# A change to a kernel

A Trainium2 kernel in Tile for eight cores. Each change is traced through the code before it is run; then its result is given, and at the end why.

## The inputs

From the reference program:

~~~python
kernel_name = 'mk_recurrent_d1_jaxref_r4_e9a0b2'
~~~

The reference program's inputs, by name, type and shape, before any split over the cores:

~~~text
L0_attn_x: bfloat16 [4, 1024, 256]
L0_attn_W_in: bfloat16 [8, 1024, 256]
L0_attn_conv_w: bfloat16 [8, 512, 4]
L0_attn_conv_b: bfloat16 [8, 512]
L0_attn_W_x: bfloat16 [8, 48, 512]
L0_attn_W_dt: bfloat16 [8, 512, 16]
L0_attn_b_dt: bfloat16 [8, 512]
L0_attn_A_log: bfloat16 [8, 512, 16]
L0_attn_D_par: bfloat16 [8, 512]
L0_attn_W_out: bfloat16 [8, 256, 512]
L0_ffn_Wr: bfloat16 [256, 8]
L0_ffn_W1: bfloat16 [8, 256, 1024]
L0_ffn_b1: bfloat16 [8, 1024]
L0_ffn_W2: bfloat16 [8, 1024, 256]
L0_ffn_b2: bfloat16 [8, 256]
~~~

## The kernel

This version passes the check below.

~~~python
from collections import deque
from contextlib import ExitStack
from concourse import mybir, bass
from concourse.libnrt import get_dma_mask_from_physical, logical_to_physical_core_id, PhysicalAddress
from concourse.masks import make_identity
BF = mybir.dt.bfloat16
F = mybir.dt.float32
ACT = mybir.ActivationFunctionType
OP = mybir.AluOpType
POOL = mybir.EngineType.Pool
DEPTH, T, TC, NCH = 8, 1024, 512, 2
NS = 16
FMAX = 3.4028234663852886e38
LIM = 1048576.0
XLIM = 1e24
MANUAL = {mybir.EngineType.Activation, mybir.EngineType.PE, mybir.EngineType.DVE}
def input_shard_spec():
    row = ("core_a", "core_b")
    return {
        "L0_attn_x": (row, None, None),
        "L0_attn_conv_w": (None, "hbm", None),
        "L0_attn_conv_b": (None, "hbm"),
        "L0_attn_W_dt": (None, "hbm", None),
        "L0_attn_b_dt": (None, "hbm"),
        "L0_attn_A_log": (None, "hbm", None),
        "L0_attn_D_par": (None, "hbm"),
    }
def kernel(tc, ins, outs):
    nc = tc.nc
    V, S, G, PE, SY = nc.vector, nc.scalar, nc.gpsimd, nc.tensor, nc.sync
    I = {k[3:]: v for k, v in ins.items()}
    I = {k.replace("attn_", "").replace("ffn_", ""): v for k, v in I.items()}
    out = outs[0]
    hs = SY.partition_id() % 2
    hv = V.partition_id() % 2
    with ExitStack() as st:
        cst = st.enter_context(tc.sbuf_pool(name="cst", bufs=1))
        dram = st.enter_context(tc.tile_pool(name="dr", bufs=1, space=bass.MemoryType.DRAM))
        ps = st.enter_context(tc.psum_pool(name="ps", bufs=3))
        psb = st.enter_context(tc.psum_pool(name="psb", bufs=3))
        psy = st.enter_context(tc.psum_pool(name="psy", bufs=1))
        def cl_tile(shape, dt, name):
            return ps.tile(shape, dt, name=name, tag="cl")
        idb = cst.tile([128, 128], BF, name="idb")
        make_identity(nc, idb[:])
        idf = cst.tile([128, 128], F, name="idf")
        make_identity(nc, idf[:])
        onec = cst.tile([128, 1], BF, name="onec")
        V.memset(onec[:], 1.0)
        ones = cst.tile([1, 128], BF, name="ones")
        V.memset(ones[:], 1.0)
        pown = cst.tile([1, NCH, TC], F, name="pown")
        ppar = cst.tile([1, NCH, TC], F, name="ppar")
        x32 = cst.tile([128, 2, T], F, name="x32")
        xb = cst.tile([128, 2, 3 + T], BF, name="xb")
        xto = cst.tile([128, 4, 256], BF, name="xto")
        gate = cst.tile([128, 4, 256], BF, name="gate")
        acc = cst.tile([128, 4, 256], F, name="acc")
        xob = cst.tile([128, 2, 4, 128], BF, name="xob")
        oh = cst.tile([128, 4, 8], F, name="oh")
        b1c = cst.tile([128, 8, 8], F, name="b1c")
        ur = cst.tile([128, NCH, 2, TC], BF, name="ur")
        yr = cst.tile([128, NCH, 2, TC], BF, name="yr")
        dB_d = [dram.tile([128 * 8193], BF, name=f"dB_d{i}") for i in range(2)]
        C_d = [dram.tile([16, TC], BF, name=f"C_d{i}") for i in range(2)]
        every = cst.tile([128, 8, 512], BF, name="every")
        every0 = dram.tile([8, 128, 512], BF, name="every0")
        def full(d, r):
            return d[0:128 * r].rearrange("(k r) -> k r", r=r)
        def diag(d, r):
            return d[:].rearrange("(k r) -> k r", r=r + 1)[:, 0:r].rearrange("k (n m) -> k n m", m=128)[:, :, 0]
        rt = st.enter_context(tc.sbuf_pool(name="rt", bufs=1))
        wt = st.enter_context(tc.sbuf_pool(name="wt", bufs=2))
        w1p = st.enter_context(tc.sbuf_pool(name="w1p", bufs=1))
        wt3 = st.enter_context(tc.sbuf_pool(name="wt3", bufs=3))
        cc = st.enter_context(tc.collective(replica_groups=[list(range(8))], shared_outs=[ur[:], yr[:], every[:], every0[:], ppar[:]], sems=8))
        def exchange(dst, src, sem):
            for arm in tc.SwitchCoreId([POOL], n=128):
                pd = logical_to_physical_core_id(arm.logical ^ 1, 0, trn_type="TRN2")
                mask = get_dma_mask_from_physical(arm.pa.phys, pd)
                pa = PhysicalAddress.from_phys(pd)
                cc.remote_dma(dst, src, remote_sem=sem, pid=pa.pnc, routing_id=pa.rid, dma_engine_mask=mask)
            cc.wait_inc(sem, bin(mask).count("1"), acquire=[dst])
        def prep_load(l):
            wi = w1p.tile([128, 4, 256], BF, name="wi")
            for j in range(2):
                SY.dma_start(wi[:, j, :], I["W_in"][l, bass.ds(hs * 256 + j * 128, 128), :])
                SY.dma_start(wi[:, 2 + j, :], I["W_in"][l, bass.ds(hs * 256 + 512 + j * 128, 128), :])
            cw = w1p.tile([128, 2, 4], BF, name="cw")
            SY.dma_start(cw[:], I["conv_w"][l].rearrange("(b p) r -> p b r", p=128))
            al = w1p.tile([128, 2, 16], BF, name="al")
            SY.dma_start(al[:], I["A_log"][l].rearrange("(b p) r -> p b r", p=128))
            vec = w1p.tile([128, 3, 2], BF, name="vec")
            for j, nm in enumerate(("conv_b", "b_dt", "D_par")):
                SY.dma_start(vec[:, j, :], I[nm][l].rearrange("(b p) -> p b", p=128))
            wd = w1p.tile([128, 2, 16], BF, name="wd")
            SY.dma_start(wd[:], I["W_dt"][l].rearrange("(b p) r -> p b r", p=128))
            wo = w1p.tile([128, 2, 2, 256], BF, name="wo")
            wx = w1p.tile([48, 2, 256], BF, name="wx")
            for s in range(2):
                off = hs * 256 if s == 0 else hs * (-256) + 256
                SY.dma_start(wx[:, s, :], I["W_x"][l, :, bass.ds(off, 256)])
                for db in range(2):
                    SY.dma_start(wo[:, db, s, :], I["W_out"][l, db * 128:(db + 1) * 128, bass.ds(off, 256)])
            return wi, cw, al, vec, wd, wo, wx
        def prep(l, W, loads):
            wi, cw, al, vec, wd, wo, wx = loads
            bias = wt.tile([128, 2, 2], F, name="bias")
            G.tensor_copy(bias[:], vec[:, 0:2, :])
            W["bias"] = bias
            dcw = w1p.tile([128, 8, 128], BF, name="dcw")
            for b in range(2):
                G.tensor_tensor(dcw[:, 4 * b:4 * b + 4], idb[:].unsqueeze(1).to_broadcast([128, 4, 128]), cw[:, b, :].unsqueeze(2).to_broadcast([128, 4, 128]), OP.mult)
            A = wt.tile([128, 2, NS], F, name="A")
            S.activation(A[:], al[:], ACT.Exp)
            G.tensor_scalar(A[:], A[:], -1.0, None, OP.mult)
            W["A"] = A
            dD = wt3.tile([128, 2, 128], BF, name="dD")
            G.tensor_tensor(dD[:], idb[:].unsqueeze(1).to_broadcast([128, 2, 128]), vec[:, 2, :].unsqueeze(2).to_broadcast([128, 2, 128]), OP.mult)
            W["dD"] = dD
            yield 1
            wxt = wt.tile([128, 4, 49], BF, name="wxt")
            V.memset(wxt[:, :, 48:49], 1.0)
            p = cl_tile([128, 4, 48], BF, "p_wx")
            for q in range(4):
                PE.transpose(p[:, q, :], wx[:, q // 2, (q % 2) * 128:(q % 2 + 1) * 128], idb[0:48, 0:48])
            S.activation(wxt[:, :, 0:48], p[:], ACT.Copy)
            W["wxt"] = wxt
            yield 1
            wdt = wt.tile([16, 2, 128], BF, name="wdt")
            p = cl_tile([16, 2, 128], BF, "p_wd")
            for cb in range(2):
                PE.transpose(p[:, cb, :], wd[:, cb, :], idb[:])
            S.activation(wdt[:], p[:], ACT.Copy)
            W["wdt"] = wdt
            yield 1
            wz = wt.tile([128, 2, 2, 128], BF, name="wz")
            p = cl_tile([128, 2, 2, 128], BF, "p_wz")
            for db in range(2):
                for cb in range(2):
                    PE.transpose(p[:, db, cb, :], wi[:, 2 + cb, db * 128:(db + 1) * 128], idb[:])
            S.activation(wz[:], p[:], ACT.Copy)
            W["wz"] = wz
            yield 1
            wk = wt.tile([128, 2, 2, 4, 128], BF, name="wk")
            for db in range(2):
                for cb in range(2):
                    p = cl_tile([128, 4, 128], F, "p_wk")
                    for k in range(4):
                        PE.matmul(p[:, k, :], wi[:, cb, db * 128:(db + 1) * 128], dcw[:, cb * 4 + k, :], start=True, stop=True)
                    S.activation(wk[:, db, cb], p[:], ACT.Copy)
                    yield 1
            W["wk"] = wk
            wot = wt3.tile([128, 4, 2, 128], BF, name="wot")
            p = cl_tile([128, 4, 2, 128], BF, "p_wo")
            for q in range(4):
                for db in range(2):
                    PE.transpose(p[:, q, db, :], wo[:, db, q // 2, (q % 2) * 128:(q % 2 + 1) * 128], idb[:])
                if q == 1:
                    yield 1
            S.activation(wot[:], p[:], ACT.Copy)
            W["wot"] = wot
            yield 1
        def router():
            xo32 = rt.tile([128, 2, 4, 128], F, name="xo32")
            for db in range(2):
                V.tensor_copy(xo32[:, db].rearrange("p (c b) k -> p c b k", b=2), x32[:, db, :].rearrange("p (c h k b) -> p c h b k", h=2, k=128, b=2)[:, :, bass.ds(hv, 1), :, :].squeeze(2))
            G.tensor_copy(xob[:], xo32[:])
            wr32 = rt.tile([128, 2, 8], F, name="wr32")
            V.tensor_copy(wr32[:], wr[:])
            pl = cl_tile([128, 4, 8], F, "pl")
            for c in range(4):
                for db in range(2):
                    PE.matmul(pl[:, c, :], xo32[:, db, c, :], wr32[:, db, :], start=(db == 0), stop=(db == 1))
            lg = rt.tile([128, 4, 8], F, name="lg")
            V.tensor_copy(lg[:], pl[:])
            mx = rt.tile([128, 4], F, name="mx")
            V.reduce_max(mx[:], lg[:], axis=mybir.AxisListType.X)
            mxb = mx[:].unsqueeze(2).to_broadcast([128, 4, 8])
            yield 1
            sh = rt.tile([128, 4, 8], F, name="sh")
            V.tensor_tensor(sh[:], lg[:], mxb, OP.subtract)
            S.activation(sh[:], sh[:], ACT.Exp)
            sm = rt.tile([128, 4], F, name="sm")
            V.reduce_sum(sm[:], sh[:], axis=mybir.AxisListType.X)
            pm = rt.tile([128, 4], F, name="pm")
            V.reciprocal(pm[:], sm[:])
            rank = rt.tile([128, 4, 8], F, name="rank")
            for e in range(8):
                V.memset(rank[:, :, e], float(8 - e))
            V.tensor_tensor(oh[:], lg[:], mxb, OP.is_ge)
            V.tensor_tensor(oh[:], oh[:], rank[:], OP.mult)
            V.reduce_max(mx[:], oh[:], axis=mybir.AxisListType.X)
            V.tensor_tensor(oh[:], oh[:], mxb, OP.is_equal)
            V.tensor_tensor(oh[:], oh[:], pm[:].unsqueeze(2).to_broadcast([128, 4, 8]), OP.mult)
            yield 1
            pb = cl_tile([128, 8, 8], BF, "pb")
            for fb in range(8):
                PE.transpose(pb[:, fb, :], b1r[:, fb * 128:(fb + 1) * 128], idb[0:8, 0:8])
            V.tensor_copy(b1c[:], pb[:])
            yield 1
        with ExitStack() as s1:
            p1 = s1.enter_context(tc.sbuf_pool(name="p1", bufs=1))
            xt = p1.tile([128, 8, 256], BF, name="xt")
            for q in range(2):
                SY.dma_start(xt[:, 4 * q:4 * q + 4, :], I["x"][0].rearrange("(t p) d -> p t d", p=128)[:, 4 * q:4 * q + 4, :])
            loads0 = prep_load(0)
            for c in range(NCH):
                SY.dma_start(xto[:, 2 * c:2 * c + 2, :], I["x"][0, bass.ds(hs * 256 + c * TC, 256), :].rearrange("(p b) d -> p b d", b=2))
            wr = rt.tile([128, 2, 8], BF, name="wr")
            SY.dma_start(wr[:], I["Wr"][:, :].rearrange("(b p) e -> p b e", p=128))
            b1r = rt.tile([8, 1024], BF, name="b1r")
            SY.dma_start(b1r[:], I["b1"][:, :])
            z = p1.tile([128, 4096], BF, name="zeros")
            G.memset(z[:], 0.0)
            for d in dB_d:
                for hh in range(2):
                    SY.dma_start(full(d, 8192)[:, hh * 4096:(hh + 1) * 4096], z[:])
            st6 = p1.tile([128, 8, 6], F, name="st6")
            mv = p1.tile([128, 8, 2], F, name="mv")
            for t in range(8):
                V.bn_stats(st6[:, t, :], xt[:, t, :])
                V.bn_aggr(mv[:, t, :], st6[:, t, :])
            rstd = p1.tile([128, 8], F, name="rstd")
            V.tensor_scalar(rstd[:], mv[:, :, 1], 1e-5, None, OP.add)
            S.activation(rstd[:], rstd[:], ACT.Ln)
            S.activation(rstd[:], rstd[:], ACT.Exp, scale=-0.5)
            xn = p1.tile([128, 8, 256], F, name="xn")
            for t in range(8):
                V.tensor_scalar(xn[:, t, :], xt[:, t, :], mv[:, t, 0:1], rstd[:, t:t + 1], OP.subtract, OP.mult)
            V.memset(xb[:, :, 0:3], 0.0)
            for q in range(2):
                for db in range(2):
                    pt = cl_tile([128, 512], F, "pt")
                    for j in range(4):
                        PE.transpose(pt[:, j * 128:(j + 1) * 128], xn[:, 4 * q + j, db * 128:(db + 1) * 128], idf[:])
                    S.activation(xb[:, db, 3 + q * 512:3 + (q + 1) * 512], pt[:], ACT.Copy)
                    V.tensor_copy(x32[:, db, q * 512:(q + 1) * 512], pt[:])
            Ws = {0: {}}
            for _ in prep(0, Ws[0], loads0):
                pass
        apool = st.enter_context(tc.sbuf_pool(name="apool", bufs=7))
        hpool = st.enter_context(tc.sbuf_pool(name="hpool", bufs=7))
        ctp = st.enter_context(tc.sbuf_pool(name="ctp", bufs=5))
        qp = st.enter_context(tc.sbuf_pool(name="qp", bufs=3))
        cl = st.enter_context(tc.sbuf_pool(name="cl", bufs=2))
        c1 = st.enter_context(tc.sbuf_pool(name="c1", bufs=1))
        def pre(l, c, W, R):
            i = l * NCH + c
            t0 = c * TC
            R["W"] = W
            u = cl.tile([128, 2, TC], BF, name="u")
            px = [cl_tile([128, TC], F, f"px{cb}") for cb in range(2)]
            for db in range(2):
                for cb in range(2):
                    for k in range(4):
                        PE.matmul(px[cb][:], W["wk"][:, db, cb, k, :], xb[:, db, t0 + k:t0 + k + TC], start=(k == 0 and db == 0), stop=(k == 3 and db == 1))
                    if db == 0 or cb == 0:
                        yield 1
            zs = cl.tile([128, 2, TC], BF, name="zs")
            pz = [cl_tile([128, TC], F, f"pz{cb}") for cb in range(2)]
            for cb in range(2):
                S.activation(u[:, cb], px[cb][:], ACT.Silu, bias=W["bias"][:, 0, cb:cb + 1])
            hold[0] = 1
            for cb in range(2):
                for db in range(2):
                    PE.matmul(pz[cb][:], W["wz"][:, db, cb, :], xb[:, db, 3 + t0:3 + t0 + TC], start=(db == 0), stop=(db == 1))
                if cb == 0:
                    yield 3
            for cb in range(2):
                S.activation(zs[:, cb], pz[cb][:], ACT.Silu)
            hold[0] = 0
            yield 2
            V.tensor_scalar(u[:], u[:], LIM, None, OP.min)
            exchange(ur[:, c], u[:], cc.sems[c])
            R["u"], R["zs"] = u, zs
            yield 6
            us = [u[:, 0, :], u[:, 1, :], ur[:, c, 0, :], ur[:, c, 1, :]]
            pd = cl_tile([49, TC], F, "pd")
            for q in range(4):
                PE.matmul(pd[:], W["wxt"][:, q, :], us[q], start=(q == 0), stop=(q == 3))
            xd = cl.tile([49, TC], BF, name="xd")
            R["xd"] = xd
            pbt = cl_tile([128, 4, NS], F, "pbt")
            for kb in range(4):
                for q in range(4):
                    PE.matmul(pbt[:, kb, :], us[q][:, kb * 128:(kb + 1) * 128], W["wxt"][:, q, 16:32], start=(q == 0), stop=(q == 3))
                if kb == 1:
                    yield 1
            V.tensor_scalar(xd[:], pd[:], LIM, -LIM, OP.min, OP.max)
            cd, dd = C_d[i % 2], dB_d[i % 2]
            SY.dma_start(cd[:], xd[32:48, :])
            yield 1
            bt = c1.tile([128, 4, NS], BF, name="bt")
            V.tensor_scalar(bt[:], pbt[:], LIM, -LIM, OP.min, OP.max)
            SY.dma_start(diag(dd, 8192), bt[:].rearrange("p b n -> p (b n)"))
            dl = cl.tile([128, 2, TC], BF, name="dl")
            pdt = [cl_tile([128, TC], F, f"pdt{cb}") for cb in range(2)]
            for cb in range(2):
                PE.matmul(pdt[cb][:], W["wdt"][:, cb, :], xd[0:16, :], start=True, stop=True)
            for cb in range(2):
                S.activation(dl[:, cb], pdt[cb][:], ACT.Softplus, bias=W["bias"][:, 1, cb:cb + 1])
            yield 1
            R["dB"] = []
            R["cb"] = []
            for q in range(4):
                dB = qp.tile([128, 4, 4, 128], BF, name="dB")
                if i == 0 and q == 0:
                    V.tensor_tensor(dB[:], idb[:].unsqueeze(1).unsqueeze(1).to_broadcast([128, 4, 4, 128]), bt[:, :, 0:4].unsqueeze(3).to_broadcast([128, 4, 4, 128]), OP.mult)
                else:
                    SY.dma_start(dB[:], full(dd, 8192).rearrange("p (b n m) -> p b n m", n=16, m=128)[:, :, 4 * q:4 * q + 4, :])
                R["dB"].append(dB)
                ct = qp.tile([128, 4, TC], BF, name="cbt")
                SY.dma_start(ct[:], cd[4 * q:4 * q + 4, :].unsqueeze(0).to_broadcast([128, 4, TC]))
                R["cb"].append(ct)
            yield 6
            du = c1.tile([128, 2, TC], BF, name="du")
            V.tensor_tensor(du[:], dl[:], u[:], OP.mult)
            R["dl"] = dl
            yield 1
            pT = cl_tile([128, 2, 4, 128], BF, "pT")
            for cb in range(2):
                for kb in range(4):
                    PE.transpose(pT[:, cb, kb, :], du[:, cb, kb * 128:(kb + 1) * 128], idb[:])
            duT = cl.tile([128, 2, 4, 128], BF, name="duT")
            S.activation(duT[:], pT[:], ACT.Copy)
            R["duT"] = duT
            yield 1
        def mass(l, c, R):
            xa = c1.tile([49, TC], BF, name="xa")
            S.activation(xa[:], R["xd"][:], ACT.Abs)
            yield 1
            pm_ = cl_tile([1, TC], F, "pmass")
            for cb in range(2):
                PE.matmul(pm_[:], onec[:], R["zs"][:, cb, :], start=(cb == 0), stop=False)
            PE.matmul(pm_[:], onec[0:49], xa[:], start=False, stop=True)
            yield 2
            if l == 0:
                S.activation(pown[:, c, :], pm_[:], ACT.Copy)
            else:
                ms = c1.tile([1, TC], F, name="ms")
                S.activation(ms[:], pm_[:], ACT.Copy)
                G.tensor_tensor(pown[:, c, :], pown[:, c, :], ms[:], OP.add)
            if l == DEPTH - 1:
                exchange(ppar[:, c], pown[:, c], cc.sems[6 + c])
            yield 1
        def post(l, c, R):
            W, py = R["W"], R["py"]
            xf = c1.tile([128, 2, 2, 128], F, name="xf")
            t0 = c * TC
            yg = c1.tile([128, 2, TC], BF, name="yg")
            for cb in range(2):
                V.scalar_tensor_tensor(yg[:, cb], R["zs"][:, cb], LIM, py[:, cb], OP.min, OP.mult)
            exchange(yr[:, c], yg[:], cc.sems[2 + c])
            yield 7
            ys = [yg[:, 0, :], yg[:, 1, :], yr[:, c, 0, :], yr[:, c, 1, :]]
            po = [cl_tile([128, TC], F, f"po{db}") for db in range(2)]
            for db in range(3):
                if db < 2:
                    for q in range(4):
                        PE.matmul(po[db][:], W["wot"][:, q, db, :], ys[q], start=(q == 0), stop=(q == 3))
                if db > 0 and l == DEPTH - 1:
                    own = "p (h k b) -> p h b k"
                    V.tensor_tensor(xf[:, db - 1].unsqueeze(1), po[db - 1][:].rearrange(own, h=2, b=2)[:, bass.ds(hv, 1)], x32[:, db - 1, t0:t0 + TC].rearrange(own, h=2, b=2)[:, bass.ds(hv, 1)], OP.add)
                elif db > 0:
                    V.tensor_tensor(x32[:, db - 1, t0:t0 + TC], po[db - 1][:], x32[:, db - 1, t0:t0 + TC], OP.add)
                    V.tensor_scalar(xb[:, db - 1, 3 + t0:3 + t0 + TC], x32[:, db - 1, t0:t0 + TC], XLIM, -XLIM, OP.min, OP.max)
                yield 1
            if l == DEPTH - 1:
                yield from final(c, xf)
        def moe_load(e):
            w1 = c1.tile([128, 2, 1024], BF, name="w1")
            w2 = c1.tile([128, 8, 256], BF, name="w2")
            b2 = c1.tile([1, 256], BF, name="b2")
            SY.dma_start(w1[:], I["W1"][e].rearrange("(b p) f -> p b f", p=128))
            SY.dma_start(w2[:], I["W2"][e].rearrange("(b p) f -> p b f", p=128))
            SY.dma_start(b2[:], I["b2"][e:e + 1, :])
            return w1, w2, b2
        def moe(e, loads):
            w1, w2, b2 = loads
            h = c1.tile([128, 8, 512], BF, name="h")
            for fb in range(8):
                ph = cl_tile([128, 512], F, "ph")
                for db in range(2):
                    PE.matmul(ph[:], w1[:, db, fb * 128:(fb + 1) * 128], xob[:, db].rearrange("p c k -> p (c k)"), start=(db == 0), stop=(db == 1))
                S.activation(h[:, fb, :], ph[:], ACT.Gelu, bias=b1c[:, fb, e:e + 1])
                hold[0] = 1 if fb < 7 else 0
                yield 1
            for c in range(4):
                po = cl_tile([128, 256], F, "po")
                for fb in range(8):
                    PE.matmul(po[:], h[:, fb, c * 128:(c + 1) * 128], w2[:, fb, :], start=(fb == 0), stop=False)
                    if fb == 3:
                        yield 1
                PE.matmul(po[:], ones[:], b2[:], start=False, stop=True)
                yield 1
                if e == 0:
                    V.tensor_scalar(acc[:, c, :], po[:], oh[:, c, e:e + 1], None, OP.mult)
                else:
                    V.scalar_tensor_tensor(acc[:, c, :], po[:], oh[:, c, e:e + 1], acc[:, c, :], OP.mult, OP.add)
                yield 1
            if e == 7:
                S.activation(gate[:], acc[:], ACT.Silu)
        def keep(c):
            init = 0.0 if c == 0 else pown[:, c - 1, TC - 1:TC]
            V.tensor_tensor_scan(pown[:, c, :], pown[:, c, :], ppar[:, c, :], init, OP.max, OP.max)
            ok = c1.tile([1, 2, 128], BF, name="ok")
            V.tensor_scalar(ok[:].unsqueeze(1), pown[:, c, :].rearrange("p (h k b) -> p h b k", h=2, b=2)[:, bass.ds(hv, 1), :, :], 0.99 * LIM, None, OP.is_lt)
            yield 1
            pk = cl_tile([128, 2], F, "pk")
            for b in range(2):
                PE.matmul(pk[:, b:b + 1], ok[:, b, :], onec[0:1], start=True, stop=True)
            yield 2
            kp = c1.tile([128, 2], F, name="kp")
            V.tensor_copy(kp[:], pk[:])
            for b in range(2):
                V.tensor_scalar(gate[:, 2 * c + b, :], gate[:, 2 * c + b, :], kp[:, b:b + 1], None, OP.mult)
            yield 1
        def final(c, xf):
            t0 = c * TC
            pf = cl_tile([128, 2, 256], F, "pf")
            for b in range(2):
                for db in range(2):
                    PE.transpose(pf[:, b, db * 128:(db + 1) * 128], xf[:, db, b, :], idf[:])
            yield 2
            s = c1.tile([128, 2, 256], F, name="sfin")
            o = c1.tile([128, 2, 256], BF, name="o")
            for b in range(2):
                V.scalar_tensor_tensor(s[:, b], pf[:, b], FMAX, gate[:, 2 * c + b, :], OP.min, OP.mult)
                V.scalar_tensor_tensor(o[:, b], s[:, b], -FMAX, xto[:, 2 * c + b, :], OP.max, OP.add)
            ev = every[:] if c else every0[:].rearrange("r p f -> p r f")
            inc = cc.remote_dma_broadcast_einops(ev, o[:].rearrange("p b d -> p (b d)"), remote_sem=cc.sems[4 + c], repeat="R p f -> S p R f")
            cc.wait_inc(cc.sems[4 + c], inc, acquire=[ev])
            for b in range(4):
                (SY if b % 2 == 0 else S).dma_start(out[b, t0:t0 + TC, :].rearrange("(r p b) d -> p r (b d)", r=2, b=2), ev[:, 2 * b:2 * b + 2])
            yield 1
        hold = [0]
        class Side:
            def __init__(self, *gens):
                self.q, self.wait = deque(gens), 0
            def step(self):
                if self.wait > 0:
                    self.wait -= 1
                    return False
                while self.q:
                    d = next(self.q[0], None)
                    if d is None:
                        self.q.popleft()
                        continue
                    self.wait = d - 1
                    return True
                return False
            def drain(self):
                while self.q:
                    self.wait = 0
                    self.step()
        n = DEPTH * NCH
        LA, LAG, LB, NSTEP = 12, 6, 1, 32
        Rs = {0: {}}
        order = [(q, cb, j) for q in range(4) for cb in range(2) for j in range(4)]
        def emit_exp(i, s):
            R = Rs[i]
            q, cb, j = order[s]
            if j % 2 == 0:
                R.setdefault("a", {})[s // 2] = apool.tile([128, 2, TC], F, name="a")
            S.activation(R["a"][s // 2][:, j % 2, :], R["dl"][:, cb, :], ACT.Exp, scale=R["W"]["A"][:, cb, 4 * q + j:4 * q + j + 1])
        def emit_b(i, s):
            R = Rs[i]
            q, cb, j = order[s]
            bp = psb.tile([128, TC], F, name="bp")
            for kb in range(4):
                PE.matmul(bp[:, kb * 128:(kb + 1) * 128], R["duT"][:, cb, kb, :], R["dB"][q][:, kb, j, :], start=True, stop=True)
            R.setdefault("bs", {})[s] = bp
        def emit_y(i, s):
            R = Rs[i]
            q, cb, j = order[s]
            if s == 0:
                R["py"] = psy.tile([128, 2, TC], F, name="py")
            py = R["py"]
            if q == 0 and j == 0:
                PE.matmul(py[:, cb, :], R["W"]["dD"][:, cb, :], R["u"][:, cb, :], start=True, stop=False)
            PE.matmul(py[:, cb, :], idb[:], R["ct"].pop(s), start=False, stop=(q == 3 and j == 3))
        with tc.manual_schedule(engines=MANUAL):
            Side(pre(0, 0, Ws[0], Rs[0])).drain()
            exp_at, y_q = [0, 0], deque()
            hc = ml = None
            ploads = prep_load(1)
            b_at = [0, 0]
            moe_at = {2 * e + 1: e for e in range(7)} | {14: 7}
            def advance_exp(i, s, most):
                while most > 0:
                    ei, es = exp_at
                    if ei >= n or ei * NSTEP + es > i * NSTEP + s + LA or ei not in Rs or "dl" not in Rs[ei]:
                        return
                    emit_exp(ei, es)
                    es += 1
                    exp_at[:] = [ei, es] if es < NSTEP else [ei + 1, 0]
                    most -= 1
            def advance_b(i, s):
                while b_at[0] * NSTEP + b_at[1] <= i * NSTEP + s + LB:
                    bi, bs = b_at
                    if bi >= n or bi not in Rs or "duT" not in Rs[bi]:
                        return
                    emit_b(bi, bs)
                    bs += 1
                    b_at[:] = [bi, bs] if bs < NSTEP else [bi + 1, 0]
            for i in range(n):
                l, c = divmod(i, NCH)
                chain, fill = [], []
                fill.append(mass(l, c, Rs[i]))
                if i > 0:
                    def late(i=i):
                        yield 2 * LAG
                        while any(a == i - 1 for a, _ in y_q):
                            yield 1
                        yield from post(*divmod(i - 1, NCH), Rs[i - 1])
                    chain.append(late())
                if i == 0:
                    fill.append(router())
                if c == 0 and l + 1 < DEPTH:
                    Ws[l + 1] = {}
                    fill.insert(0, prep(l + 1, Ws[l + 1], ploads))
                elif c == 1 and l + 2 < DEPTH:
                    ploads = prep_load(l + 2)
                if i + 1 in moe_at:
                    ml = moe_load(moe_at[i + 1])
                if i in moe_at:
                    fill.insert(0, moe(moe_at[i], mloads))
                mloads = ml
                if i + 1 < n:
                    ln, cn = divmod(i + 1, NCH)
                    Rs[i + 1] = {}
                    chain.append(pre(ln, cn, Ws[ln], Rs[i + 1]))
                if i == n - 1:
                    fill += [keep(0), keep(1)]
                chain, fill = Side(*chain), Side(*fill)
                if i == 0:
                    chain.wait = fill.wait = 12
                    advance_exp(0, 0, LA)
                new = cl.tile([128, 2, NS], F, name="hc")
                for s in range(NSTEP):
                    q, cb, j = order[s]
                    if not hold[0]:
                        advance_exp(i, s, 3 if s == 0 and i == 0 else 2)
                    while exp_at[0] < i or exp_at[0] == i and exp_at[1] <= s:
                        advance_exp(i, s, 1)
                    if s == NSTEP - 1:
                        chain.drain()
                        fill.drain()
                    R = Rs[i]
                    advance_b(i, s)
                    busy = s < NSTEP - 1 and chain.step()
                    if j % 2 == 0:
                        H = hpool.tile([128, 2, TC], BF, name="H")
                    init = 0.0 if c == 0 else hc[:, cb, 4 * q + j:4 * q + j + 1]
                    V.tensor_tensor_scan(H[:, j % 2, :], R["a"][s // 2][:, j % 2, :], R["bs"].pop(s)[:], init, OP.mult, OP.add)
                    if j % 2 == 1:
                        R["a"].pop(s // 2)
                        if c < NCH - 1:
                            G.tensor_copy(new[:, cb, 4 * q + j - 1:4 * q + j + 1], H[:, :, TC - 1])
                        ct = ctp.tile([128, 2, TC], BF, name="ct")
                        (V if i == n - 1 and s >= NSTEP - 3 else G).tensor_tensor(ct[:], H[:], R["cb"][q][:, j - 1:j + 1, :], OP.mult)
                        R.setdefault("ct", {})
                        for k in range(2):
                            R["ct"][s - 1 + k] = ct[:, k, :]
                            y_q.append((i, s - 1 + k))
                    most = 2
                    while y_q and most > 0:
                        yi, ys_ = y_q[0]
                        if i * NSTEP + s - (yi * NSTEP + ys_) < LAG or (ys_ < 4 and yi == i and s < LAG + 3):
                            break
                        y_q.popleft()
                        emit_y(yi, ys_)
                        most -= 1
                    if s < NSTEP - 1:
                        busy = chain.step() or busy
                        if not busy or s % 3 == 0:
                            fill.step()
                hc = new
            while y_q:
                emit_y(*y_q.popleft())
            Side(post(DEPTH - 1, 1, Rs[n - 1])).drain()
~~~

## The check

Each version is built for the chip and then run in the instruction-level simulator with its race detector on. The run must end, and the outputs must be finite and agree with the reference within bounds. A version can fail by a data race, a semaphore race, a deadlock, NaN or inf, wrong values, a read of memory that it has not written, or a refusal by the build. The simulator fills memory that was never written with NaN and refuses most reads of bytes that still belong to an earlier tile. Tile gives a tile its slot at its first write; tiles of one tag take their slots in the order in which the code first writes them, while other ready work may be reordered; a deadlock over slots is found when the kernel is built.

## Change 1, to the kernel above

~~~diff
--- before.py
+++ after.py
@@ -13,6 +13,7 @@
 FMAX = 3.4028234663852886e38
 LIM = 1048576.0
 XLIM = 1e24
+BIG, AMIN = 1e30, 1e-27
 MANUAL = {mybir.EngineType.Activation, mybir.EngineType.PE, mybir.EngineType.DVE}
 def input_shard_spec():
     row = ("core_a", "core_b")
@@ -37,7 +38,7 @@
         cst = st.enter_context(tc.sbuf_pool(name="cst", bufs=1))
         dram = st.enter_context(tc.tile_pool(name="dr", bufs=1, space=bass.MemoryType.DRAM))
         ps = st.enter_context(tc.psum_pool(name="ps", bufs=3))
-        psb = st.enter_context(tc.psum_pool(name="psb", bufs=3))
+        psb = st.enter_context(tc.psum_pool(name="psb", bufs=2))
         psy = st.enter_context(tc.psum_pool(name="psy", bufs=1))
         def cl_tile(shape, dt, name):
             return ps.tile(shape, dt, name=name, tag="cl")
@@ -113,7 +114,7 @@
                 G.tensor_tensor(dcw[:, 4 * b:4 * b + 4], idb[:].unsqueeze(1).to_broadcast([128, 4, 128]), cw[:, b, :].unsqueeze(2).to_broadcast([128, 4, 128]), OP.mult)
             A = wt.tile([128, 2, NS], F, name="A")
             S.activation(A[:], al[:], ACT.Exp)
-            G.tensor_scalar(A[:], A[:], -1.0, None, OP.mult)
+            G.tensor_scalar(A[:], A[:], -1.0, -AMIN, OP.mult, OP.min)
             W["A"] = A
             dD = wt3.tile([128, 2, 128], BF, name="dD")
             G.tensor_tensor(dD[:], idb[:].unsqueeze(1).to_broadcast([128, 2, 128]), vec[:, 2, :].unsqueeze(2).to_broadcast([128, 2, 128]), OP.mult)
@@ -240,9 +241,9 @@
             for _ in prep(0, Ws[0], loads0):
                 pass
         apool = st.enter_context(tc.sbuf_pool(name="apool", bufs=7))
-        hpool = st.enter_context(tc.sbuf_pool(name="hpool", bufs=7))
-        ctp = st.enter_context(tc.sbuf_pool(name="ctp", bufs=5))
-        qp = st.enter_context(tc.sbuf_pool(name="qp", bufs=3))
+        hpool = st.enter_context(tc.sbuf_pool(name="hpool", bufs=5))
+        ctp = st.enter_context(tc.sbuf_pool(name="ctp", bufs=7))
+        qp = st.enter_context(tc.sbuf_pool(name="qp", bufs=4))
         cl = st.enter_context(tc.sbuf_pool(name="cl", bufs=2))
         c1 = st.enter_context(tc.sbuf_pool(name="c1", bufs=1))
         def pre(l, c, W, R):
@@ -305,8 +306,8 @@
             R["cb"] = []
             for q in range(4):
                 dB = qp.tile([128, 4, 4, 128], BF, name="dB")
-                if i == 0 and q == 0:
-                    V.tensor_tensor(dB[:], idb[:].unsqueeze(1).unsqueeze(1).to_broadcast([128, 4, 4, 128]), bt[:, :, 0:4].unsqueeze(3).to_broadcast([128, 4, 4, 128]), OP.mult)
+                if i == 0 and q < 2:
+                    (V if q == 0 else G).tensor_tensor(dB[:], idb[:].unsqueeze(1).unsqueeze(1).to_broadcast([128, 4, 4, 128]), bt[:, :, 4 * q:4 * q + 4].unsqueeze(3).to_broadcast([128, 4, 4, 128]), OP.mult)
                 else:
                     SY.dma_start(dB[:], full(dd, 8192).rearrange("p (b n m) -> p b n m", n=16, m=128)[:, :, 4 * q:4 * q + 4, :])
                 R["dB"].append(dB)
@@ -316,6 +317,13 @@
             yield 6
             du = c1.tile([128, 2, TC], BF, name="du")
             V.tensor_tensor(du[:], dl[:], u[:], OP.mult)
+            if c > 0:
+                a0 = cl.tile([128, 2, NS], F, name="a0")
+                V.tensor_tensor(a0[:], W["A"][:], dl[:, :, 0:1].to_broadcast([128, 2, NS]), OP.mult)
+                S.activation(a0[:], a0[:], ACT.Exp)
+                R["a0"] = a0
+                R["inj"] = cl.tile([128, 2, NS], BF, name="inj")
+            V.memset(dl[:, :, 0:1], BIG)
             R["dl"] = dl
             yield 1
             pT = cl_tile([128, 2, 4, 128], BF, "pT")
@@ -345,12 +353,11 @@
                 exchange(ppar[:, c], pown[:, c], cc.sems[6 + c])
             yield 1
         def post(l, c, R):
-            W, py = R["W"], R["py"]
+            W = R["W"]
             xf = c1.tile([128, 2, 2, 128], F, name="xf")
             t0 = c * TC
-            yg = c1.tile([128, 2, TC], BF, name="yg")
-            for cb in range(2):
-                V.scalar_tensor_tensor(yg[:, cb], R["zs"][:, cb], LIM, py[:, cb], OP.min, OP.mult)
+            emit_yg(l * NCH + c, 1)
+            yg = R["yg"]
             exchange(yr[:, c], yg[:], cc.sems[2 + c])
             yield 7
             ys = [yg[:, 0, :], yg[:, 1, :], yr[:, c, 0, :], yr[:, c, 1, :]]
@@ -455,34 +462,45 @@
                     self.wait = 0
                     self.step()
         n = DEPTH * NCH
-        LA, LAG, LB, NSTEP = 12, 6, 1, 32
+        LA, LAG, LB, NSTEP, NPAIR = 12, 6, 1, 32, 16
         Rs = {0: {}}
-        order = [(q, cb, j) for q in range(4) for cb in range(2) for j in range(4)]
+        order = [(q, cb, j) for cb in range(2) for q in range(4) for j in range(4)]
         def emit_exp(i, s):
             R = Rs[i]
             q, cb, j = order[s]
             if j % 2 == 0:
                 R.setdefault("a", {})[s // 2] = apool.tile([128, 2, TC], F, name="a")
             S.activation(R["a"][s // 2][:, j % 2, :], R["dl"][:, cb, :], ACT.Exp, scale=R["W"]["A"][:, cb, 4 * q + j:4 * q + j + 1])
-        def emit_b(i, s):
+        def emit_b(i, p):
             R = Rs[i]
-            q, cb, j = order[s]
-            bp = psb.tile([128, TC], F, name="bp")
-            for kb in range(4):
-                PE.matmul(bp[:, kb * 128:(kb + 1) * 128], R["duT"][:, cb, kb, :], R["dB"][q][:, kb, j, :], start=True, stop=True)
-            R.setdefault("bs", {})[s] = bp
+            bp = psb.tile([128, 2, TC], F, name="bp")
+            for k in range(2):
+                q, cb, j = order[2 * p + k]
+                for kb in range(4):
+                    carry = kb == 0 and i % NCH > 0
+                    PE.matmul(bp[:, k, kb * 128:(kb + 1) * 128], R["duT"][:, cb, kb, :], R["dB"][q][:, kb, j, :], start=True, stop=not carry)
+                    if carry:
+                        PE.matmul(bp[:, k, 0:1], idb[:], R["inj"][:, cb, 4 * q + j:4 * q + j + 1], start=False, stop=True)
+            R.setdefault("bs", {})[p] = bp
+        def emit_inj(i, cb, hc):
+            R = Rs[i]
+            V.tensor_tensor(R["inj"][:, cb], R["a0"][:, cb], hc[:, cb], OP.mult)
         def emit_y(i, s):
             R = Rs[i]
             q, cb, j = order[s]
-            if s == 0:
-                R["py"] = psy.tile([128, 2, TC], F, name="py")
-            py = R["py"]
             if q == 0 and j == 0:
-                PE.matmul(py[:, cb, :], R["W"]["dD"][:, cb, :], R["u"][:, cb, :], start=True, stop=False)
-            PE.matmul(py[:, cb, :], idb[:], R["ct"].pop(s), start=False, stop=(q == 3 and j == 3))
+                R["py"] = psy.tile([128, TC], F, name="py")
+                PE.matmul(R["py"][:], R["W"]["dD"][:, cb, :], R["u"][:, cb, :], start=True, stop=False)
+            PE.matmul(R["py"][:], idb[:], R["ct"].pop(s), start=False, stop=(q == 3 and j == 3))
+        def emit_yg(i, cb):
+            R = Rs[i]
+            if cb == 0:
+                R["yg"] = cl.tile([128, 2, TC], BF, name="yg")
+            V.scalar_tensor_tensor(R["yg"][:, cb], R["zs"][:, cb], LIM, R["py"][:], OP.min, OP.mult)
+            gated.add((i, cb))
         with tc.manual_schedule(engines=MANUAL):
             Side(pre(0, 0, Ws[0], Rs[0])).drain()
-            exp_at, y_q = [0, 0], deque()
+            exp_at, y_q, gated, late_yg = [0, 0], deque(), set(), []
             hc = ml = None
             ploads = prep_load(1)
             b_at = [0, 0]
@@ -496,14 +514,14 @@
                     es += 1
                     exp_at[:] = [ei, es] if es < NSTEP else [ei + 1, 0]
                     most -= 1
-            def advance_b(i, s):
-                while b_at[0] * NSTEP + b_at[1] <= i * NSTEP + s + LB:
+            def advance_b(i, p):
+                while b_at[0] * NPAIR + b_at[1] <= i * NPAIR + p + LB:
                     bi, bs = b_at
                     if bi >= n or bi not in Rs or "duT" not in Rs[bi]:
                         return
                     emit_b(bi, bs)
                     bs += 1
-                    b_at[:] = [bi, bs] if bs < NSTEP else [bi + 1, 0]
+                    b_at[:] = [bi, bs] if bs < NPAIR else [bi + 1, 0]
             for i in range(n):
                 l, c = divmod(i, NCH)
                 chain, fill = [], []
@@ -542,37 +560,46 @@
                     q, cb, j = order[s]
                     if not hold[0]:
                         advance_exp(i, s, 3 if s == 0 and i == 0 else 2)
-                    while exp_at[0] < i or exp_at[0] == i and exp_at[1] <= s:
-                        advance_exp(i, s, 1)
-                    if s == NSTEP - 1:
-                        chain.drain()
-                        fill.drain()
                     R = Rs[i]
-                    advance_b(i, s)
-                    busy = s < NSTEP - 1 and chain.step()
-                    if j % 2 == 0:
+                    p = s // 2
+                    if s % 2 == 0:
+                        while exp_at[0] < i or exp_at[0] == i and exp_at[1] <= s + 1:
+                            advance_exp(i, s, 1)
+                        if s == 2 and c > 0:
+                            emit_inj(i, 1, hc)
+                        if s == NSTEP - 2:
+                            chain.drain()
+                            fill.drain()
+                            if c + 1 < NCH:
+                                emit_inj(i + 1, 0, new)
+                        advance_b(i, p)
+                        busy = s < NSTEP - 2 and chain.step()
                         H = hpool.tile([128, 2, TC], BF, name="H")
-                    init = 0.0 if c == 0 else hc[:, cb, 4 * q + j:4 * q + j + 1]
-                    V.tensor_tensor_scan(H[:, j % 2, :], R["a"][s // 2][:, j % 2, :], R["bs"].pop(s)[:], init, OP.mult, OP.add)
-                    if j % 2 == 1:
-                        R["a"].pop(s // 2)
+                        flat = "p k t -> p (k t)"
+                        V.tensor_tensor_scan(H[:].rearrange(flat), R["a"].pop(p)[:].rearrange(flat), R["bs"].pop(p)[:].rearrange(flat), 0.0, OP.mult, OP.add)
                         if c < NCH - 1:
-                            G.tensor_copy(new[:, cb, 4 * q + j - 1:4 * q + j + 1], H[:, :, TC - 1])
+                            G.tensor_copy(new[:, cb, 4 * q + j:4 * q + j + 2], H[:, :, TC - 1])
                         ct = ctp.tile([128, 2, TC], BF, name="ct")
-                        (V if i == n - 1 and s >= NSTEP - 3 else G).tensor_tensor(ct[:], H[:], R["cb"][q][:, j - 1:j + 1, :], OP.mult)
-                        R.setdefault("ct", {})
+                        (V if i == n - 1 and s >= NSTEP - 4 else G).tensor_tensor(ct[:], H[:], R["cb"][q][:, j:j + 2, :], OP.mult)
                         for k in range(2):
-                            R["ct"][s - 1 + k] = ct[:, k, :]
-                            y_q.append((i, s - 1 + k))
-                    most = 2
-                    while y_q and most > 0:
-                        yi, ys_ = y_q[0]
-                        if i * NSTEP + s - (yi * NSTEP + ys_) < LAG or (ys_ < 4 and yi == i and s < LAG + 3):
-                            break
-                        y_q.popleft()
-                        emit_y(yi, ys_)
-                        most -= 1
-                    if s < NSTEP - 1:
+                            R.setdefault("ct", {})[s + k] = ct[:, k, :]
+                            y_q.append((i, s + k))
+                        while late_yg:
+                            emit_yg(*late_yg.pop())
+                        most = 4
+                        while y_q and most > 0:
+                            yi, ys_ = y_q[0]
+                            before = (yi, 0) if ys_ == 16 else (yi - 1, 1)
+                            if i * NSTEP + s - (yi * NSTEP + ys_) < LAG - 1 or ys_ % 16 == 0 and before[0] >= 0 and before not in gated:
+                                break
+                            y_q.popleft()
+                            emit_y(yi, ys_)
+                            if ys_ == 15:
+                                late_yg.append((yi, 0))
+                            most -= 1
+                    else:
+                        busy = s < NSTEP - 2 and chain.step()
+                    if s < NSTEP - 2:
                         busy = chain.step() or busy
                         if not busy or s % 3 == 0:
                             fill.step()
~~~

### Trace

1. The hunks in order.
- Constants `BIG, AMIN = 1e30, 1e-27` are added.
- `psb` goes from 3 to 2 buffers. `A` gains `OP.min` with `-AMIN`.
- `hpool` 7 to 5, `ctp` 5 to 7, `qp` 3 to 4 (tags `dB` and `cbt`).
- For `i == 0`, `q == 1` is built by G from `bt`.
- New `a0`, `inj` in `cl`; `V.memset(dl[:, :, 0:1], BIG)`.
- `post` takes `yg` from `emit_yg`; its tag moves from `c1` to `cl`.
- `order` becomes cb-outer; `bp` is a pair tile; `emit_inj` adds the carry; `py` is `[128, TC]` per cb; the set `gated` and list `late_yg` appear.
- `advance_b` counts pairs; the step loop scans 1024 elements at even `s`, and drains at `NSTEP - 2`.

2. PSUM banks. `ps` has 3 one-bank slots (largest `p_wo`, 4·2·128·2 = 2048 B). `bp` is 2·512·4 = 4096 B, two banks, two slots: 4. `py` is 2048 B: 1. The sum is 3 + 4 + 1 = 8 banks, which is all there are. Closed.

3. Is the reset of the recurrence sound? `a` at t = 0 is `exp(BIG * A)`. With `A <= -1e-27` the argument is at most about -1000, so it is 0. The flat scan over `p (k t)` starts at 0.0 and meets a = 0 at t = 0 of k = 1, so the second state does not inherit the first. `du` and `a0` read `dl` before the memset in V order, and `R["dl"]` is set only after the memset, so no exponential is traced earlier.

4. Does the carry survive the `start` flags? For each k: kb = 0 with `start=True`, then one column with `start=False`, then kb = 1 with `start=True`. The Trainium skill's PSUM page says that a first matmul clears bits over the bank, not data, and that a matmul without it adds where the bit is set. Column 0 is complete before kb = 1 clears anything. k = 1 lies in the other bank. The addition is `a0 * hc`, the old term. It is rounded to bf16, the same precision as the other operands here.

5. Who writes `inj` before it is read? For i = 1, cb = 0 is written at s = 30 of i = 0, after `chain.step()` made the tile and before `advance_b(0, 15)` emits (1, 0). `new[:, 0]` was filled at s = 0..14. For cb = 1 the write is at s = 2 of i = 1, from `hc`; its first reader is p = 8, emitted at p = 7. Closed by those two lines.

6. Do the slots of `a` and `bp` cycle? At even s = 2p, exponentials reach s + 12, pair p + 6; live pairs are p..p + 6, seven for seven slots. At odd s they reach s + 12 = 2(p + 6) + 1, still pair p + 6. `bp` p + 1 takes the slot of p - 1, whose scan is already in V's order. Trip p = 15 emits (i + 1, 0) in the slot of pair 14. No cycle.

7. `py` has one slot. `ys` 14 and 15 go out at s = 20, so `late_yg` holds (i, 0). At s = 22 `emit_yg(i, 0)` precedes `emit_y(i, 16)`. For cb = 1, `ys` 30 and 31 go out at s = 4 of i + 1. `late` first waits 12 steps at two per s, so it reaches `post` at s = 6, before the y loop, and adds (i, 1) to `gated`. `ys` 0 of i + 1 needs distance 5 and goes out at that s = 6. For i = 0, `before[0]` is -1 and no gate holds. After the last trip only cb = 1 entries remain, and the final `post` gates them. About four `ct` pairs are live against seven slots; H is read by G at once.

8. `qp` under the new order: does re-reading every q for cb = 1 make a deadlock? `dB(i, 3)` is last used by p = 15, emitted at s = 28, while `pre(i + 1)` traces its DMAs earlier. Those DMAs wait on SY. The first PE reader of the new tiles is (i + 1, 0) at s = 30, after every PE use of the old ones; its `dB` q = 0 waits only for p = 9. `cbt(i + 1, 0)` waits for G at s = 18. No earlier PE, V or S instruction needs the waiting loads. With four slots the order closes.

9. Operands. G's `dB` for q = 1 reads `idb` and `bt`, both SBUF. V's scan takes one PSUM input and one SBUF input. `emit_yg` also has only one tensor from PSUM. `yg` has two slots, and the readers of `yg(i - 2)` were drained in i - 1. The exchanges keep their semaphores and their order.

10. SBUF space, in bytes per partition, since growth is not small: `qp` +8192, `hpool` -4096, `ctp` +4096, `yg` +2048, `a0` +256, `inj` +128: +10624.
- `cst`: 48576 (the large ones are `x32` 8192, `every` 8192, `xb` about 4128, and `pown`, `ppar`, `acc`, `ur`, `yr` at 4096 each).
- `rt`: 6720. `wt`: 2·6208 = 12416. `w1p`: 7360. `wt3`: 3·2560 = 7680. Running total 82752.
- Passing code: `apool` 28672, `hpool` 14336, `ctp` 10240, `qp` 24576, `cl` 2·9344 = 18688, `c1` 29856. Total 209120.
- Changed code: `apool` 28672, `hpool` 10240, `ctp` 14336, `qp` 32768, `cl` 2·11584 = 23168, `c1` 27808. Total 82752 + 136992 = 219744.
`p1` is closed before these pools open, so it adds nothing.

11. Against which limit? The Trainium skill's SBUF page gives 224 KiB active and about 208 KiB usable after the 16 KiB descriptor scratch. 208 KiB is 212992. The passing total is 3872 under it; the changed total is 6752 over it. It would fit only if the scratch were not reserved (229376). No printed line gives the scratch up. All these pools are open together, every tag has at least as many tiles as slots, and nothing overlaps them. The passing code's `every0` in DRAM beside `every` in SBUF agrees with a space that had no 8 KiB left.

12. Weighing. The arithmetic, carry, gating and slot orders close in steps 3 to 9. The one fault is space: the fourth `qp` slot and double-buffered `yg` go past 208 KiB, on every schedule, at build. The remaining doubt is whether the builder keeps the 16 KiB aside. The forecast is a refusal by the build for lack of SBUF.

Verdict before the run: the build refuses it (chance of passing: 39 in 100).

### Result

The version was refused by the build.

~~~text
ValueError: Not enough space for pool "c1" with 27.15625 kb per partition, max_allocated=0 in MemoryType.SB. There was 20.40625 kb per partition left
Pool allocated at kernel.py:248
~~~

## Trying a fix

Steps 10 and 11 found this: "c1" wants 27.15625 kb (27808 B) and 20.40625 kb (20896 B) is left, so 6912 B must go. Cb-outer `order` needs all four `qp` slots; `hpool` and `ctp` hold more slots than their tiles' lifetimes require.

~~~diff
--- before.py
+++ after.py
@@ -242,6 +242,6 @@
                 pass
         apool = st.enter_context(tc.sbuf_pool(name="apool", bufs=7))
-        hpool = st.enter_context(tc.sbuf_pool(name="hpool", bufs=5))
-        ctp = st.enter_context(tc.sbuf_pool(name="ctp", bufs=7))
+        hpool = st.enter_context(tc.sbuf_pool(name="hpool", bufs=3))
+        ctp = st.enter_context(tc.sbuf_pool(name="ctp", bufs=5))
         qp = st.enter_context(tc.sbuf_pool(name="qp", bufs=4))
         cl = st.enter_context(tc.sbuf_pool(name="cl", bufs=2))
~~~

Four 2048 B slots free 8192 B, leaving 29088 B for 27808 B. `H` of pair p takes the slot of p - 3, whose G readers are traced in that earlier trip. `ct` of p takes the slot of p - 5, whose `emit_y` is traced by trip p - 2, since `LAG - 1` lets pair p - 3 out at trip p. No slot cycle arises. The remaining risk is a fault in the change that the build never reached, such as the `qp` loads or the carry. Chance of passing: 77 in 100.

The patched version produced NaN or inf.

~~~text
concourse.bass_interp.WorkerFailure: Worker process crashed during simulation: 1 (exit code 1), 2 (exit code 1), 3 (exit code 1), 4 (exit code 1), 5 (exit code 1), 6 (exit code 1), 7 (exit code 1), 8 (exit code 1)
Worker 1 raised bass_rust.NonfiniteError: dt.bfloat16@dl_536_set:[[1024, 128], [1, 512]]_scaled_and_biased has 128 nonfinite elements, 0.1953125%
(The other workers' errors are in this exception's `raised`, and on stderr.)
~~~

### A second try, on top of the first

The space fault is gone: the build passed, and a fault that the refusal had hidden now shows. The message names `dl`, 128 partitions by 512 elements, after scale and bias: the input of the exponential in `emit_exp`. Its 128 nonfinite values of 65536 are one per partition on average, which matches the column that `V.memset(dl[:, :, 0:1], BIG)` filled. There `1e30 * A` leaves fp32 once |A| exceeds about 3.4e8. The drawn `A_log` is not printed, so such an A is likely, not shown. `AMIN` bounds |A| only from below. The repair can supply a zero coefficient without that product. Zeroing column 0 of both rows of `a` just before the scan does so for every A, so `BIG` and `AMIN` can go.

~~~diff
--- before.py
+++ after.py
@@ -14,5 +14,4 @@
 LIM = 1048576.0
 XLIM = 1e24
-BIG, AMIN = 1e30, 1e-27
 MANUAL = {mybir.EngineType.Activation, mybir.EngineType.PE, mybir.EngineType.DVE}
 def input_shard_spec():
@@ -115,5 +114,5 @@
             A = wt.tile([128, 2, NS], F, name="A")
             S.activation(A[:], al[:], ACT.Exp)
-            G.tensor_scalar(A[:], A[:], -1.0, -AMIN, OP.mult, OP.min)
+            G.tensor_scalar(A[:], A[:], -1.0, None, OP.mult)
             W["A"] = A
             dD = wt3.tile([128, 2, 128], BF, name="dD")
@@ -324,5 +323,4 @@
                 R["a0"] = a0
                 R["inj"] = cl.tile([128, 2, NS], BF, name="inj")
-            V.memset(dl[:, :, 0:1], BIG)
             R["dl"] = dl
             yield 1
@@ -577,5 +575,7 @@
                         H = hpool.tile([128, 2, TC], BF, name="H")
                         flat = "p k t -> p (k t)"
-                        V.tensor_tensor_scan(H[:].rearrange(flat), R["a"].pop(p)[:].rearrange(flat), R["bs"].pop(p)[:].rearrange(flat), 0.0, OP.mult, OP.add)
+                        ap = R["a"].pop(p)
+                        V.memset(ap[:, :, 0:1], 0.0)
+                        V.tensor_tensor_scan(H[:].rearrange(flat), ap[:].rearrange(flat), R["bs"].pop(p)[:].rearrange(flat), 0.0, OP.mult, OP.add)
                         if c < NCH - 1:
                             G.tensor_copy(new[:, cb, 4 * q + j:4 * q + j + 2], H[:, :, TC - 1])
~~~

The exponentials again read the true `dl`, as in the passing kernel, so the huge product is gone. Both exponentials of a pair are traced before the memset, and the scan follows it on V, so the reset holds and no new slot order arises. `a0` still carries the first coefficient through `inj`. SBUF use is unchanged. The remaining risk is in parts not yet run to the end: the carry matmul, the `yg` gating and the bf16 rounding of the carry. Chance of passing: 80 in 100.

The patched version passed the check.

The run confirms that the paired scan, the carry and the gating pass in the simulator with three `H` and five `ct` slots; it was not run on a chip. The patch cures both faults. It gives up four slots of lookahead and the `BIG` reset, and adds one V memset per pair. That `A` was large still rests on inputs not printed, and no run tested the removal of the `AMIN` bound alone.

## Why change 1 failed

The rule behind the refusal is that pools open together share the usable space of a partition, about 208 KiB by the Trainium skill's SBUF page, and the build refuses a pool that does not fit in what the pools already open have left; here that is "c1", which is opened last. Before the change, three `qp` slots and a single `yg` slot kept the kernel within that space, with less than 4 KiB spare.

The first run showed a second fault. Under a check that refuses inf, a sentinel that is multiplied by data must keep the product finite over the whole range of the data, and a bound on one side of `A` guards only one end. The scalar engine's exponential gives 0 for minus infinity, so an overflow of this product is refused as a nonfinite value in the run and would not by itself give a wrong coefficient. `BIG * A` had a safe small end through `AMIN` and no safe large end, which agrees with the run; the values of `A_log` are not printed. Before the change, `dl` kept its true first column and each scan took its own `init`, so no such product existed. Writing the zero into `a` itself depends on no value of `A`.

On a chip. The build refuses this version, so no program exists and nothing reaches a chip.

The trace in hindsight. The forecast was right, and by the right cause. Steps 10 and 11 decided it: their total is 82752 + 136992 = 219744 B. Both margins in step 11 (3872 B under, 6752 B over) are 160 B too favourable: its sum leaves 21056 B before `c1` against 212992 B, where the message leaves 20896 B. Those 160 B are in no printed line. The result settles the doubt of step 12: the space behaves as if the descriptor scratch were kept aside.

Step 12 also calls space the one fault, and the first run of the tries contradicts that. Step 3 looked only at the smallest |A|, where the product with `BIG` is still negative enough, and did not ask what happens at the largest. The build's refusal had kept this out of sight. The patched version keeps the carry, the pair tiles, the gating and the four `qp` slots of steps 4 to 8, and it passed; it replaces the reset of step 3 and takes slots from `hpool` and `ctp`.

To carry over. When a change adds slots to a pool of large tiles or moves a tile into a pool with more buffers, add up every open SBUF pool in bytes against about 208 KiB per partition, since less than 4 KiB was free here before the change. When it plants a sentinel that is multiplied by data, work out the product at both ends of the data's range.
